# A change to a kernel

A Trainium2 kernel in raw Bass. Each change is traced through the code before it is run; then its result is given, and at the end why.

## The inputs

The reference program's inputs, by name, type and shape:

~~~text
x: float32 [12500, 32]
src: int32 [400000]
dst: int32 [400000]
edge_attr_3: float32 [400000, 3]
edge_attr_32: float32 [400000, 32]
edge_attr_4: float32 [400000, 4]
edge_attr_5: float32 [400000, 5]
edge_attr_8: float32 [400000, 8]
edge_weight1: float32 [400000, 1]
L0_gnn_W1: float32 [32, 64]
L0_gnn_b1: float32 [64]
L0_gnn_W2: float32 [64, 256]
L0_gnn_b2: float32 [256]
L0_gnn_si_w0: float32 [8, 8]
L0_gnn_si_w1: float32 [8, 8]
L1_gnn_W: float32 [6, 8, 8]
L2_gnn_W1: float32 [32, 64]
L2_gnn_b1: float32 [64]
L2_gnn_W2: float32 [64, 32]
L2_gnn_b2: float32 [32]
L3_gnn_W1: float32 [8, 64]
L3_gnn_b1: float32 [64]
L3_gnn_W2: float32 [64, 64]
L3_gnn_b2: float32 [64]
L3_gnn_W3: float32 [64, 256]
L3_gnn_b3: float32 [256]
L3_gnn_Ws: float32 [8, 8]
L3_gnn_Wv: float32 [8, 8]
~~~

## The kernel

This version passes the check below. Parts that the changes do not touch are left out, as marked.

~~~python
from contextlib import ExitStack
import concourse.bass as bass
import numpy as np
from concourse import mybir
F32 = mybir.dt.float32
I32 = mybir.dt.int32
U32 = mybir.dt.uint32
BF16 = mybir.dt.bfloat16
ALU = mybir.AluOpType
ACT = mybir.ActivationFunctionType
AX = mybir.AxisListType.X
DVE_ONLY = [mybir.EngineType.DVE]
NODES, EDGES, FEAT, MUL = 12500, 400000, 32, 8
P = 128
TILES = 5
BLOCK = TILES * P
SLOTS = 4
REAL_BLOCKS = EDGES // BLOCK
TURNS = -(-REAL_BLOCKS // SLOTS)
# ... lines 20 to 26 stand in the diff
SUPER = REAL_BLOCKS // SUPERS
STILES = SUPER * TILES
COVERED = 124
BY_CELL = COVERED * SUPER
ROWS_UNTIL = 12
BY_ROW = ROWS_UNTIL // 2
ROW_SLOTS = 2
FOUR = 4
CAP = 64
WIDTHS = ((28, 56), (56, 108), (84, 152), (COVERED, 216))
DSTS = WIDTHS[-1][1]
BINS = 100
PARTS = 3
SAME = 4
QUAD = 4
CELL_TILES = BINS * CAP // P
# ... lines 43 to 51 left out
HID = 64
WPATHS = 4 * MUL * MUL
HARM = 9
OUTER = 4 * FEAT + 5 * 3 * MUL
OCH = 125
NT = 125
NODE_TILES = NODES // NT
# ... lines 59 to 63 left out
V_V = 3 * MUL * MUL // 2
MSG = MUL + V_V + 3 * MUL
LO_SPLIT = REAL_BLOCKS // 125
def edge_order(a, fill=0):
    a = np.concatenate([a, np.full((BLOCKS * BLOCK - EDGES,) + a.shape[1:], fill, a.dtype)])
    a = a.reshape((BLOCKS, TILES, P) + a.shape[1:])
    a = np.moveaxis(a, 1, 2)
    return np.ascontiguousarray(np.concatenate([a, a[:SLOTS]]))
def edge_major(a):
    a = np.concatenate([a, np.zeros((BLOCKS * BLOCK - EDGES, a.shape[1]), a.dtype)])
    a = np.moveaxis(a.reshape(BLOCKS, BLOCK, -1), 1, 2)
# ... lines 75 to 84 left out
    b, n, _ = blocks.shape
    return np.ascontiguousarray(blocks.reshape(b, n, 2, HALF).transpose(0, 2, 1, 3)).reshape(b, 2 * n, HALF)
def message_sums():
    m = np.zeros((MSG, FEAT), np.float32)
# ... lines 89 to 150 left out
def build(nc, a, out):
    with ExitStack() as ctx:
        dram = lambda name, shape, dt: nc.dram_tensor(name, shape, dt, kind="Internal").ap()
        sb = lambda name, shape, dt=F32: ctx.enter_context(nc.sbuf_tensor(name, shape, dt))
        x1, x3 = (dram(f"x_after_{n}", [NODES, FEAT], F32) for n in ("weighted0", "convolved"))
        u1, u2 = (dram(f"conv_rows_{n}", [NODES, FEAT], F32) for n in (1, 2))
        lo_row = dram("lowest_target", [1, BLOCKS], F32)
# ... lines 158 to 161 left out
        k = {
            "nc": nc,
            "local": sb("local", [P, BLOCKS, TILES]),
            "iota0": sb("iota0", [P, WINDOW]),
            "lo": sb("lo", [1, BLOCKS]),
# ... lines 167 to 188 left out
        with ExitStack() as conv:
            held = lambda name, shape, dt: conv.enter_context(nc.sbuf_tensor(name, shape, dt))
            k["rest"] = held("rest", [P, BLOCKS, TILES], F32)
# ... lines 192 to 205 left out
def setup(nc, a, k, lo_row, span_row, self_w, self_scale):
    with ExitStack() as ctx:
        sb = lambda name, shape, dt=F32: ctx.enter_context(nc.sbuf_tensor(name, shape, dt))
        sem = lambda name: ctx.enter_context(nc.semaphore(name))
        by_block = sb("by_block", [125, LO_SPLIT, BLOCK], I32)
        by_block_f = sb("by_block_f", [125, LO_SPLIT, BLOCK])
        by_lane = sb("by_lane", [P, BLOCKS * TILES], I32)
# ... lines 213 to 216 left out
        none = sb("none", [1, BLOCKS - REAL_BLOCKS])
        lo_all = sb("lo_all", [P, BLOCKS])
# ... lines 219 to 229 left out
        with nc.Block() as block:
            @block.sync
            def _(sp):
                sp.dma_start(by_block[:, :, :], a["dst"].rearrange("(p b e) -> p b e", b=LO_SPLIT, e=BLOCK))\
# ... lines 234 to 242 left out
                sp.dma_start(lo_row[0:1, 0:REAL_BLOCKS].rearrange("o (p b) -> (o p) b", b=LO_SPLIT), lowest[:, :])\
                  .then_inc(lo_stored, 16)
                sp.dma_start(lo_row[0:1, REAL_BLOCKS:BLOCKS], none[:, :]).then_inc(lo_stored, 16)
# ... lines 246 to 248 left out
                sp.dma_start(lo_all[:, :], lo_row.broadcast_to([P, BLOCKS])).then_inc(lo_loaded, 16)
# ... lines 250 to 252 left out
            def _(pool):
# ... lines 254 to 257 left out
                pool.iota(k["iota0"][:, :], pattern=[[1, WINDOW]], base=0, channel_multiplier=0,
# ... lines 259 to 276 left out
            def _(act):
                for g, ps in enumerate(own_ps):
                    first, last = g * QUAD * QUAD, min((g + 1) * QUAD * QUAD, NODE_TILES)
                    act.wait_ge(own_mixed, g + 1)
                    nc.scalar.activation(k["u"][0:NT, first:last, :].rearrange("p j f -> p (j f)"),
                                         ps[:, 0:(last - first) * FEAT], ACT.Copy).then_inc(own_copied, 1)
                act.wait_ge(own_copied, len(own_ps))
            @block.vector
            def _(dve):
# ... lines 286 to 306 left out
                dve.tensor_tensor(k["local"][:, :, :], k["local"][:, :, :],
                                  lo_all[:, :, None].broadcast_to([P, BLOCKS, TILES]), ALU.subtract)\
# ... lines 309 to 313 left out
                by_super = lo_all[:, 0:REAL_BLOCKS].rearrange("p (s b) -> p s b", b=SUPER)
# ... lines 315 to 326 left out
def hold(engine, sem, value, passed):
    engine.wait_ge(sem, value)
    engine.sem_inc(passed, 1)
class Turns:
    def __init__(self, engine, k):
        self.engine = engine
        self.passes = engine.value_load(k["passes"][0:1, 0:1], min_val=0, max_val=NODES) // WINDOW + 1
    def flat(self):
        return self.engine.Fori(0, self.passes * TURNS, 1)
def load_blocks(sp, k, loads, used, loaded, ended):
    def fill(slot, block):
        for dst, src in loads:
            sp.dma_start(dst[slot], src(block)).then_inc(loaded[slot], 16)
# ... lines 340 to 342 left out
    with sp.Fori(0, turns.passes, 1) as p:
        with sp.Fori(0, TURNS, 1) as i:
            for s in range(SLOTS):
                sp.wait_ge(used, (p * TURNS + i) * SLOTS + s + 1)
                fill(s, i * SLOTS + (SLOTS + s))
    for s in range(SLOTS):
        hold(sp, loaded[s], (turns.passes * TURNS + 1) * (16 * len(loads)), ended)
# ... lines 350 to 358 left out
class Windows:
    def __init__(self, dve, k, iota, base_f, base, stepped, parts, lead=1, blocks=BLOCKS):
        self.dve, self.k, self.iota, self.base_f, self.base, self.stepped = dve, k, iota, base_f, base, stepped
        self.lead = lead
        if parts is None:
            dve.sem_inc(stepped, 1)
        else:
            dve.memset(k["acc"][0:parts[0], 0:parts[1], :], 0.0).then_inc(stepped, 1)
        dve.tensor_copy(iota[:, :], k["iota0"][:, :]).then_inc(stepped, 1)
        dve.memset(base_f[:, :], float(NODES)).then_inc(stepped, 1)
        dve.wait_ge(stepped, 3)
        dve.tensor_copy(base_f[:, lead:lead + blocks], k["lo"][:, 0:blocks]).then_inc(stepped, 1)
        dve.wait_ge(stepped, 4)
        dve.tensor_copy(base[:, :], base_f[:, :]).then_inc(stepped, 1)
        dve.wait_ge(stepped, 5)
    def next_window(self, p):
        dve = self.dve
        dve.tensor_scalar(self.iota[:, :], self.iota[:, :], float(WINDOW), None, ALU.add).then_inc(self.stepped, 1)
        dve.tensor_scalar(self.base_f[:, :], self.base_f[:, :], float(WINDOW), float(NODES), ALU.add, ALU.min)\
           .then_inc(self.stepped, 1)
        dve.wait_ge(self.stepped, p * 3 + 7)
        dve.tensor_copy(self.base[:, :], self.base_f[:, :]).then_inc(self.stepped, 1)
        dve.wait_ge(self.stepped, p * 3 + 8)
    def bases(self, at, count=SLOTS):
        return nc_values(self.k["nc"], self.base[0:1, bass.ds(at, count)])
    def one_hot(self, dst, block, local="local"):
        return self.dve.tensor_tensor(
            dst[:, :, :], self.iota[:, None, :].broadcast_to([P, TILES, WINDOW]),
            self.k[local][:, bass.ds(block, 1), :].rearrange("p b t -> p (b t)")[:, :, None]
            .broadcast_to([P, TILES, WINDOW]), ALU.is_equal)
def nc_values(nc, row):
    return nc.values_load_multi_w_load_instructions(row, engines=DVE_ONLY, min_val=0, max_val=NODES)[1]
def weighted_edges(nc, a, k, name, table, feats, fan_in, weights, biases, func):
    deep = len(weights) == 3
    halves = 2 if deep else 1
    fan_rows = halves * fan_in
    with ExitStack() as ctx:
        sb = lambda n, shape, dt=F32: ctx.enter_context(nc.sbuf_tensor(f"{name}_{n}", shape, dt))
        sem = lambda n: ctx.enter_context(nc.semaphore(f"{name}_{n}"))
        ring = lambda n, shape, dt=F32: [sb(f"{n}{s}", shape, dt) for s in range(SLOTS)]
        psum = lambda n, shape: ctx.enter_context(nc.psum_tensor(f"{name}_{n}_ps", shape, F32))
        idx, feat, sh = ring("idx", [P, TILES], I32), ring("feat", [fan_rows, BLOCK // halves]), ring("sh", [P, TILES, 4])
        rows, onehot, prod = ring("rows", [P, TILES, FEAT]), ring("onehot", [P, TILES, WINDOW]), ring("prod", [P, TILES, MSG])
        hidden = ring("hidden", [P, BLOCK])
        first = sb("first", [P, HALF])
        w_in, w_mid, w_out = sb("w_in", [fan_rows, halves * HID]), sb("w_mid", [P, 2, HID]), sb("w_out", [P, WPATHS])
        b_in, b_mid = sb("b_in", [halves * HID, 1]), sb("b_mid", [HID, 1])
        iota = sb("iota", [P, WINDOW])
        base_f, base = sb("base_f", [1, BEHIND + BLOCKS]), sb("base", [1, BEHIND + BLOCKS], I32)
        vsh = sb("vsh", [P, TILES, MUL, 3])
        scaled_pair = [sb(f"scaled{s}", [P, TILES, MUL + FEAT]) for s in range(2)]
        to_s = sb("to_s", [P, TILES, MUL, 2 * MUL])
        s_v = sb("s_v", [P, TILES, MUL, MUL])
        v_v = sb("v_v", [P, TILES, 3 * MUL, MUL])
        sums = sb("sums", [P, TILES, MUL])
        banks = [psum("weights0", [P, 3 * 512]), psum("weights1", [P, 3 * 512])]
        hid_ps = psum("hid", [P, 512])
        win_ps = psum("win", [P, 512])
        loaded, gathered = [sem(f"loaded{s}") for s in range(SLOTS)], [sem(f"gathered{s}") for s in range(SLOTS)]
        fed = [sem(f"fed{s}") for s in range(SLOTS)]
# ... lines 419 to 424 stand in the diff
        PARAMS = 16 * (4 if not deep else 9)
        PER_BLOCK = 3 if deep else 2
# ... lines 427 to 433 stand in the diff
                sp.wait_ge(ones, ZEROED)
                for h in range(halves):
                    sp.dma_start(w_in[h * fan_in:(h + 1) * fan_in, h * HID:(h + 1) * HID], a[weights[0]]).then_inc(params, 16)
                    sp.dma_start(b_in[h * HID:(h + 1) * HID, :], a[biases[0]].rearrange("(h o) -> h o", o=1))\
                      .then_inc(params, 16)
                if deep:
                    for h in range(2):
                        sp.dma_start(w_mid[h * HID:(h + 1) * HID, h, :], a[weights[1]]).then_inc(params, 16)
                    sp.dma_start(b_mid[:, :], a[biases[1]].rearrange("(h o) -> h o", o=1)).then_inc(params, 16)
                sp.dma_start(w_out[0:HID, :], a[weights[-1]]).then_inc(params, 16)
                sp.dma_start(w_out[HID:HID + 1, :], a[biases[-1]].rearrange("(o n) -> o n", o=1)).then_inc(params, 16)
# ... lines 445 to 454 left out
                for s in range(EARLY):
                    sp.wait_ge(pre_ready, s * PER_BLOCK + LAST_FEED)
                    feed(s, 0 * SLOTS + (SLOTS + s))
                with sp.Fori(0, turns.passes, 1) as p:
                    with sp.Fori(0, TURNS - 1, 1) as i:
                        for s in range(SLOTS):
                            n = (p * TURNS + i) * SLOTS + s
                            sp.wait_ge(pre_ready, (n + EARLY) * PER_BLOCK + LAST_FEED)
                            feed((s + EARLY) % SLOTS, i * SLOTS + (SLOTS + s + EARLY))
                            sp.wait_ge(msg_ready, n + 1)
                            fill(s, i * SLOTS + (SLOTS + s))
                    for s in range(SLOTS):
                        n = (p * TURNS + (TURNS - 1)) * SLOTS + s
                        sp.wait_ge(pre_ready, (n + EARLY) * PER_BLOCK + LAST_FEED)
                        feed((s + EARLY) % SLOTS, 0 * SLOTS + (s + EARLY))
                        sp.wait_ge(msg_ready, n + 1)
                        fill(s, 0 * SLOTS + s)
                for s in range(SLOTS):
                    hold(sp, loaded[s], (turns.passes * TURNS + 1) * 32, ended)
                    hold(sp, fed[s], (turns.passes * TURNS + (1 + (s < EARLY))) * 16, ended)
# ... lines 475 to 477 left out
            @block.tensor
            def _(pe):
                def hidden_mm(b, slot, u):
                    if isinstance(b, int) and b * PER_BLOCK + u == 0:
                        pe.wait_ge(params, PARAMS)
                    else:
                        hold(pe, hidden_ready, b * PER_BLOCK + u, held)
                    if deep and u > 0:
                        mm = pe.matmul(hid_ps[0:HID, 0:HALF], w_mid[:, u - 1, :], first[:, :], start=True, stop=True)
                    else:
# ... lines 488 to 533 stand in the diff
                    for u in range(PER_BLOCK):
                        act.wait_ge(pre_ready, b * PER_BLOCK + u + 1)
                        if deep and u == 0:
                            step = nc.scalar.activation(first[:, :], hid_ps[:, 0:HALF], func, bias=b_in[:, 0:1])
                        else:
                            half = u - 1 if deep else u
                            step = nc.scalar.activation(
                                hidden[slot][0:HID, half * HALF:(half + 1) * HALF], hid_ps[0:HID, 0:HALF], func,
                                bias=(b_mid if deep else b_in)[:, 0:1])
# ... lines 543 to 553 stand in the diff
                    dve.memset(hidden[s][HID:, :], 0.0).then_inc(ones, 1)
# ... lines 555 to 560 stand in the diff
                dve.wait_ge(params, PARAMS)
                dots = w_out[0:HID + 1, 0:2 * MUL * MUL].rearrange("h (o q i) -> h o q i", q=2, i=MUL)[:, :, 0, :]
                dve.tensor_scalar(dots, dots, float(1 / np.sqrt(3.0)), None, ALU.mult).then_inc(ones, 1)
# ... lines 564 to 577 stand in the diff
                        for s in range(SLOTS):
                            n = g * SLOTS + s
                            x, h, scaled = rows[s], sh[s], scaled_pair[s % 2]
                            harm = h[:, :, 1:4][:, :, None, :].broadcast_to([P, TILES, MUL, 3])
                            vecs = x[:, :, MUL:].rearrange("p t (i m) -> p t i m", m=3)
                            win.one_hot(onehot[s], i * SLOTS + s).then_inc(vec, 1)
                            dve.wait_ge(gathered[s], g * (16 * TILES) + 16 * TILES)
                            dve.wait_ge(loaded[s], g * 32 + 32)
                            dve.tensor_tensor(vsh[:, :, :, :], vecs, harm, ALU.mult).then_inc(vec, 1)
                            dve.tensor_tensor(scaled[:, :, MUL:], x[:, :, :],
                                              h[:, :, 0:1].broadcast_to([P, TILES, FEAT]), ALU.mult)\
                               .then_inc(rows_scaled, 1)
                            dve.wait_ge(w_ready, n + 1)
                            w = banks[s % 2][:, 0:TILES * WPATHS].rearrange("p (t n) -> p t n", t=TILES)
                            w_s = w[:, :, 0:2 * MUL * MUL].rearrange("p t (o i) -> p t o i", o=MUL)
                            w_sv = w[:, :, 2 * MUL * MUL:3 * MUL * MUL].rearrange("p t (o i) -> p t o i", o=MUL)
                            w_vv = w[:, :, 3 * MUL * MUL:].rearrange("p t (o i) -> p t o i", o=MUL)
                            dve.tensor_tensor(s_v[:, :, :, :], w_sv,
                                              x[:, :, None, 0:MUL].broadcast_to([P, TILES, MUL, MUL]), ALU.mult)
                            dve.wait_ge(vec, n * VEC + 2)
                            dve.tensor_reduce(scaled[:, :, 0:MUL], vsh[:, :, :, :], AX, ALU.add).then_inc(vec, 1)
                            dve.wait_ge(rows_scaled, n + 1)
                            for m in range(3):
                                v_m = scaled[:, :, 2 * MUL:].rearrange("p t (i m) -> p t m i", m=3)[:, :, m]
                                last = dve.tensor_tensor(
                                    v_v[:, :, m * MUL:(m + 1) * MUL, :], w_vv,
                                    v_m[:, :, None, :].broadcast_to([P, TILES, MUL, MUL]), ALU.mult)
                            last.then_inc(vec, 1)
                            dve.wait_ge(vec, n * VEC + 3)
                            dve.tensor_tensor(to_s[:, :, :, :], w_s,
                                              scaled[:, :, None, 0:2 * MUL].broadcast_to([P, TILES, MUL, 2 * MUL]),
                                              ALU.mult).then_inc(w_used, 1)
                            if s == 0:
                                bases = win.bases(i * SLOTS)
                            dve.wait_ge(w_used, n + 3)
                            dve.tensor_reduce(sums[:, :, :], s_v[:, :, :, :], AX, ALU.add).then_inc(vec, 1)
                            dve.tensor_reduce(prod[s][:, :, 0:MUL], to_s[:, :, :, :], AX, ALU.add)
# ... lines 615 to 628 stand in the diff
def coupled_edges(nc, a, k, table, cells, targets):
    with ExitStack() as ctx:
        sb = lambda n, shape, dt=F32: ctx.enter_context(nc.sbuf_tensor(f"coupled_{n}", shape, dt))
        sems = []
        sem = lambda n: sems.append(nc.alloc_semaphore(f"coupled_{n}")) or sems[-1]
        ring = lambda n, shape, dt=F32: [sb(f"{n}{s}", shape, dt) for s in range(DEEP)]
        bank = lambda n: ctx.enter_context(nc.psum_tensor(f"coupled_{n}", [P, 512], F32))
        idx, sh = ring("idx", [P, TILES], I32), ring("sh", [P, TILES, HARM])
        rows, onehot = ring("rows", [P, TILES, FEAT]), ring("onehot", [P, TILES, WINDOW])
        prod = ring("prod", [P, TILES, 2 * OCH])
        numbers_ps, place_ps = bank("numbers"), bank("place")
        iota, bin_of, rank = numbers_ps[:, 0:WINDOW], numbers_ps[:, P:P + STILES], numbers_ps[:, 2 * P:2 * P + STILES]
        BANK_OF = (0, 1, 0, 1, 2)
        harm_banks, win_banks = [bank(f"harm{b}") for b in range(3)], [bank(f"win{b}") for b in range(3)]
        harm = [harm_banks[b][:, 0:TILES * HARM] for b in BANK_OF]
        win_ps = [win_banks[b] for b in BANK_OF]
        base_f, base = sb("base_f", [1, LAG + REAL_BLOCKS]), sb("base", [1, LAG + REAL_BLOCKS], I32)
        loaded, gathered = [sem(f"loaded{s}") for s in range(DEEP)], [sem(f"gathered{s}") for s in range(DEEP)]
        msg_ready, spread, summed, stepped, ones = sem("msg_ready"), sem("spread"), sem("summed"), sem("stepped"), sem("ones")
        started, ended, harm_ready = sem("started"), sem("ended"), sem("harm_ready")
        ONES = 2 * DEEP + 3
        AT, LATER = STILES * BINS, STILES * (BINS + 2 * CAP)
# ... lines 651 to 653 left out
        at = spare[:, AT:LATER].rearrange("p (t c r) -> p t c r", c=2, r=CAP)
# ... lines 655 to 658 left out
        earlier, same_bin = sb("earlier", [P, P], BF16), sb("same_bin", [BINS, BINS], BF16)
        src_i = sb("src_i", [P, STILES], I32)
        src_f, src_row, src1 = (sb(n, [P, STILES]) for n in ("src_f", "src_row", "src1"))
        same, ahead, before, far = (sb(n, [P, STILES]) for n in ("same", "ahead", "before", "far"))
        dst1 = sb("dst1", [P, SUPER, TILES])
        cell, dst = sb("cell", [BINS, 2, CAP], BF16), sb("dst", [P, CELL_TILES, SAME], BF16)
# ... lines 665 to 672 left out
        with nc.Block() as block:
            @block.sync
            def _(sp):
# ... lines 676 to 685 left out
                def store_dst(i, turn):
                    sp.wait_ge(dst_copied, turn + 2)
                    sp.dma_start(targets[bass.ds(i, 1)].rearrange("o p c -> (o p) c"),
                                 dst[:, :, :].rearrange("p t c -> p (t c)")).then_inc(dst_stored, 16)
                def round_of(g, i, following):
                    n = g * DEEP + DEEP
                    sp.wait_ge(msg_ready, n + 1)
                    fill(0, following * DEEP)
                    sp.wait_ge(msg_ready, n + 2)
# ... lines 695 to 698 left out
                    sp.wait_ge(msg_ready, n + 3)
                    fill(2, following * DEEP + 2)
                    store_dst(i, g)
                    for s in range(3, DEEP):
                        sp.wait_ge(msg_ready, n + (s + 1))
# ... lines 704 to 733 left out
            def _(pe):
                def scatter(g, s):
                    pe.wait_ge(msg_ready, g * DEEP + (s + 1 + DEEP))
                    for c in range(2):
                        for t in range(TILES):
                            mm = pe.matmul(win_ps[s][0:OCH, c * WINDOW:(c + 1) * WINDOW],
                                           prod[s][:, t, c * OCH:(c + 1) * OCH], onehot[s][:, t, :],
                                           start=(t == 0), stop=(t == TILES - 1))
                    mm.then_inc(spread, 1)
                def place(g):
                    pe.wait_ge(at_ready, g + 1)
                    pe.wait_ge(copied, g + 1)
                    for t in range(STILES):
                        mm = pe.matmul(cell_ps, in_bin[:, t, :], at[:, t, :, :].rearrange("p c r -> p (c r)"),
# ... lines 748 to 764 left out
                pe.sem_inc(spread, LAG)
                pe.sem_inc(turned, 1)
                pe.wait_ge(ones, ONES)
# ... lines 768 to 779 left out
            def _(act):
                def harmonics(g, s):
                    act.wait_ge(loaded[s], g * 32 + 32)
                    act.wait_ge(msg_ready, g * DEEP + s + (DEEP + 1 - BEFORE[s]))
# ... lines 784 to 791 left out
                def copy_dst(g):
                    act.wait_ge(turned, g + 2)
                    act.wait_ge(dst_stored, g * 16 + 16)
                    nc.scalar.activation(dst[:, :, :], dst_ps[:, :, None].broadcast_to([P, CELL_TILES, SAME]), ACT.Copy)\
                      .then_inc(dst_copied, 1)
                def numbers_at_rank(g):
                    act.wait_ge(rank_ready, g + 1)
                    dst1_flat = dst1[:, :, :].rearrange("p b t -> p (b t)")
                    for t in range(STILES):
                        nc.scalar.activation(at[:, t, 0, :], at_rank[:, t, :], ACT.Copy, scale=src1[:, t:t + 1])
                        last = nc.scalar.activation(at[:, t, 1, :], at_rank[:, t, :], ACT.Copy,
                                                    scale=dst1_flat[:, t:t + 1])
                    last.then_inc(at_ready, 1)
                passes = Turns(act, k).passes
                act.sem_inc(msg_ready, DEEP)
                act.sem_inc(copied, 1)
                act.sem_inc(dst_copied, 1)
                act.sem_inc(cell_stored, 16)
                act.sem_inc(dst_stored, 16)
                act.wait_ge(set_up, 1)
                act.sem_inc(at_ready, 1)
# ... lines 813 to 825 left out
            def _(dve):
                for s in range(DEEP):
                    dve.memset(prod[s][:, :, OUTER:OUTER + 1], 1.0).then_inc(ones, 1)
                    dve.memset(prod[s][:, :, OUTER + 1:], 0.0).then_inc(ones, 1)
                for some in win_banks:
                    dve.memset(some[:, 0:2 * WINDOW], 0.0).then_inc(ones, 1)
# ... lines 832 to 837 left out
                win = Windows(dve, k, iota, base_f, base, stepped, (P, 2), LAG, REAL_BLOCKS)
                dve.wait_ge(ones, ONES)
                dve.wait_ge(step, ONCE)
                dve.sem_inc(set_up, 1)
                dve.sem_inc(summed, 1)
                passes = Turns(dve, k).passes
                def add_window(spread_to, adds, s, at):
                    dve.wait_ge(spread, spread_to)
                    dve.wait_ge(summed, adds + 1)
                    dst = k["acc"][0:OCH, :, bass.ds(at, WINDOW)]
                    dve.tensor_tensor(dst, dst, win_ps[s][0:OCH, 0:2 * WINDOW].rearrange("p (c w) -> p c w", c=2),
                                      ALU.add).then_inc(summed, 1)
# ... lines 850 to 876 left out
                def ranks_of_super(g, i):
                    base = g * STEPS + ONCE
                    tiles = [P, STILES, CAP]
# ... lines 880 to 895 left out
                    dve.tensor_tensor(at_rank[:, :, :], k["from0"][:, None, 0:CAP].broadcast_to(tiles),
                                      rank[:, :, None].broadcast_to(tiles), ALU.is_equal).then_inc(rank_ready, 1)
                    dve.tensor_scalar(k["covered"][:, bass.ds(i, 1), :].rearrange("p o t -> p (o t)"), rank[:, :],
                                      float(CAP), -GONE, ALU.is_lt, ALU.mult).then_inc(step, 1)
                with dve.Fori(0, passes, 1) as p:
                    with dve.Fori(0, ROUNDS, 1) as i:
                        g = p * ROUNDS + i
                        for s in range(DEEP):
                            n = g * DEEP + s
                            x, h = rows[s], harm[s].rearrange("p (t c) -> p t c", t=TILES)
                            if s == 0:
                                bases = win.bases(i * DEEP, DEEP)
                            win.one_hot(onehot[s], i * DEEP + s)
                            add_window(n + 1, n + p * LAG, (s - LAG) % DEEP, bases[s])
                            dve.wait_ge(gathered[s], g * (16 * TILES) + 16 * TILES)
                            dve.wait_ge(harm_ready, n + 1)
                            dve.tensor_tensor(
                                prod[s][:, :, 0:4 * FEAT].rearrange("p t (c f) -> p t c f", c=4),
                                h[:, :, 0:4][:, :, :, None].broadcast_to([P, TILES, 4, FEAT]),
                                x[:, :, None, :].broadcast_to([P, TILES, 4, FEAT]), ALU.mult)
                            dve.tensor_tensor(
                                prod[s][:, :, 4 * FEAT:OUTER].rearrange("p t (c f) -> p t c f", c=5),
                                h[:, :, 4:9][:, :, :, None].broadcast_to([P, TILES, 5, 3 * MUL]),
                                x[:, :, None, MUL:].broadcast_to([P, TILES, 5, 3 * MUL]), ALU.mult)\
                                .then_inc(msg_ready, 1)
# ... lines 921 to 924 left out
                    last = win.bases(REAL_BLOCKS, LAG)
                    for j in range(LAG):
                        add_window((p + 1) * REAL_BLOCKS + j + 1, (p + 1) * REAL_BLOCKS + p * LAG + j,
                                   (j - LAG) % DEEP, last[j])
                    win.next_window(p)
        nc.clear_and_free_semaphores(sems)
        nc.all_engine_barrier()
class Rest:
    def __init__(self, engine, k):
        self.passes = engine.value_load(k["rest_passes"][0:1, 0:1], min_val=0, max_val=NODES) // WINDOW + 1
        self.turns = engine.value_load(k["rest_turns"][0:1, 0:1], min_val=1, max_val=TURNS)
def count_rest(nc, k, missed_row):
    with ExitStack() as ctx:
        sb = lambda n, shape, dt=F32: ctx.enter_context(nc.sbuf_tensor(f"missed_{n}", shape, dt))
        sems = []
        sem = lambda n: sems.append(nc.alloc_semaphore(f"missed_{n}")) or sems[-1]
        flags = sb("flags", [P, REAL_BLOCKS, TILES])
# ... lines 942 to 944 left out
        with nc.Block() as block:
# ... lines 946 to 953 left out
            def _(dve):
                dve.tensor_copy(k["rest"][:, REAL_BLOCKS:, :], k["local"][:, REAL_BLOCKS:, :]).then_inc(step, 1)
                dve.tensor_scalar(widest_f[:, :], k["passes"][:, :], 0.0, None, ALU.add).then_inc(step, 1)
                dve.tensor_scalar(flags[:, BY_CELL:, :], k["local"][:, BY_CELL:REAL_BLOCKS, :], float(WINDOW), -GONE,
# ... lines 958 to 962 left out
                dve.tensor_tensor(k["rest"][:, BY_CELL:REAL_BLOCKS, :], k["local"][:, BY_CELL:REAL_BLOCKS, :],
                                  flags[:, BY_CELL:, :], ALU.add).then_inc(step, 1)
                dve.wait_ge(step, 5)
                dve.tensor_scalar(flags[:, :, :], k["rest"][:, 0:REAL_BLOCKS, :], -GONE / 2, None, ALU.is_gt)\
# ... lines 967 to 974 left out
                dve.tensor_scalar(turns_f[:, :], total[:, :], float(TURNS - 1), 1.0, ALU.mult, ALU.add).then_inc(step, 1)
# ... lines 976 to 1004 left out
def cell_sweep(nc, a, k, name, cells, targets, table):
    with ExitStack() as ctx:
        sb = lambda n, shape, dt=F32: ctx.enter_context(nc.sbuf_tensor(f"{name}_{n}", shape, dt))
        sems = []
        sem = lambda n: sems.append(nc.alloc_semaphore(f"{name}_{n}")) or sems[-1]
        psum = lambda n, shape: ctx.enter_context(nc.psum_tensor(f"{name}_{n}_ps", shape, F32))
# ... lines 1011 to 1017 left out
        rows_ps = [psum(f"rows{b}", [P, 512]) for b in range(PACKS // 2)]
        sum_ps = pair(psum, "sum", [P, 512])
        src_loaded = [sem(f"src_loaded{h}") for h in range(2)]
        params, zeroed, numbered = sem("params"), sem("zeroed"), pair(lambda n, _: sem(n), "numbered", None)
        current = pair(lambda n, shape: sb(n, shape, BF16), "current", [P, HALF_TILES, SAME])
        row_ready, dst_ready = sem("row_ready"), sem("dst_ready")
        gathered, copied, spread, summed = sem("gathered"), sem("copied"), sem("spread"), sem("summed")
        HALF_PACKS = PACKS // 2
        idx = sb("idx", [P, BY_ROW, TILES], I32)
        onehot = pair(sb, "onehot", [P, TILES, WINDOW])
        fetched = [sb(f"fetched{q}", [P, TILES, FEAT]) for q in range(ROW_SLOTS)]
        win_ps = psum("win", [P, 512])
# ... lines 1030 to 1032 left out
        REAL_ROW = REAL_BLOCKS - BY_CELL
# ... lines 1034 to 1043 left out
        with nc.Block() as block:
# ... lines 1045 to 1080 left out
            def _(pe):
# ... lines 1082 to 1092 left out
                def scatter(n, g, width):
                    h, b = g // HALF_PACKS, g % HALF_PACKS
                    if g % HALF_PACKS == 0:
                        pe.wait_ge(dst_ready, n * 2 + h + 1)
                        pe.wait_ge(summed, n * 2 + h + 1)
# ... lines 1098 to 1102 left out
                    mm.then_inc(spread, 1)
                def spread_rows(i, q):
# ... lines 1105 to 1107 left out
                    for t in range(TILES):
                        mm = pe.matmul(win_ps[0:FEAT, 0:WINDOW], fetched[q][:, t, :], onehot[q][:, t, :],
                                       start=(t == 0), stop=(t == TILES - 1))
                    mm.then_inc(win_spread, 1)
                def supers(i, width, with_rows, last):
                    for s in range(FOUR):
                        n = i * FOUR + s
                        for g in range(PACKS):
                            if not (last and s == FOUR - 1 and g + AHEAD >= PACKS):
# ... lines 1117 to 1120 left out
                pe.sem_inc(gathered, PACKS)
                pe.sem_inc(spread, PACKS)
                pe.wait_ge(zeroed, 1 + PACKS // 2)
# ... lines 1124 to 1127 left out
            def _(act):
                act.sem_inc(copied, HALF_PACKS)
                with act.Fori(0, COVERED, 1) as n:
                    for g in range(PACKS):
                        b = g % HALF_PACKS
                        act.wait_ge(gathered, n * PACKS + g + 1 + PACKS)
                        act.wait_ge(spread, n * PACKS + g + 1 + HALF_PACKS)
# ... lines 1135 to 1138 left out
            def _(dve):
                dve.memset(idx[:, REAL_ROW:, :], 0).then_inc(padded, 1)
                dve.memset(k["acc"][:, 0, :], 0.0).then_inc(zeroed, 1)
                for b in range(PACKS // 2):
                    dve.memset(rows[b][:, :, wide:], 0.0).then_inc(zeroed, 1)
                dve.sem_inc(summed, 2)
                dve.wait_ge(zeroed, 1 + PACKS // 2)
                def half(n, h, width):
# ... lines 1147 to 1150 left out
                    dve.wait_ge(spread, n * PACKS + (h + 1) * HALF_PACKS)
# ... lines 1152 to 1157 left out
                def add(n, h, at, width):
                    dve.wait_ge(spread, n * PACKS + (h + 1) * HALF_PACKS + PACKS)
                    dve.wait_ge(summed, n * 2 + h + 2)
                    dst = k["acc"][:, 0, bass.ds(at, width)]
                    dve.tensor_tensor(dst, dst, sum_ps[h][0:PARTS * FEAT, 0:width], ALU.add).then_inc(summed, 1)
                def one_hot(j, q):
                    rows = k["local"][:, bass.ds(j + BY_CELL, 1), :].rearrange("p b t -> p (b t)")
                    wide_hot = [P, TILES, WINDOW]
                    dve.tensor_tensor(onehot[q][:, :, :], k["iota0"][:, None, :].broadcast_to(wide_hot),
                                      rows[:, :, None].broadcast_to(wide_hot), ALU.is_equal).then_inc(hot, 1)
                def add_rows(n, j, at):
                    dve.wait_ge(win_spread, j + 1)
                    dve.wait_ge(summed, n * 2 + 4)
                    dst = k["acc"][0:FEAT, 0, bass.ds(at, WINDOW)]
                    dve.tensor_tensor(dst, dst, win_ps[0:FEAT, 0:WINDOW], ALU.add).then_inc(win_added, 1)
                def super_of(n, width, next_width, j=None, q=0, rows_before=BY_ROW):
                    row = j is not None
                    if row:
                        one_hot(j, q)
                    half(n, 1, width)
                    at = nc_values(nc, k["add_at"][0:1, bass.ds(n, 1), 0:1 + row].rearrange("o n c -> o (n c)"))
                    dve.wait_ge(win_added, rows_before + 1)
                    add(n, 0, at[0], width)
                    if next_width is not None:
                        half(n + 1, 0, next_width)
                    add(n, 1, at[0], width)
                    if row:
                        add_rows(n, j, at[1])
# ... lines 1186 to 1196 left out
                dve.sem_inc(win_added, 1)
                half(0, 0, WIDTHS[0][1])
                for part, (first, until, width) in enumerate(segments()):
                    last = WIDTHS[part + 1][1] if until < COVERED else None
# ... lines 1201 to 1204 left out
                    supers(until // FOUR - 1, width, until <= ROWS_UNTIL, last)
        nc.clear_and_free_semaphores(sems)
        nc.all_engine_barrier()
def conv_edges(nc, a, k, name, table):
    with ExitStack() as ctx:
        sb = lambda n, shape, dt=F32: ctx.enter_context(nc.sbuf_tensor(f"{name}_{n}", shape, dt))
        sem = lambda n: ctx.enter_context(nc.semaphore(f"{name}_{n}"))
        ring = lambda n, shape, dt=F32: [sb(f"{n}{s}", shape, dt) for s in range(SLOTS)]
        idx = ring("idx", [P, TILES], I32)
        rows, onehot = ring("rows", [P, TILES, FEAT]), ring("onehot", [P, TILES, WINDOW])
        iota, base_f, base = sb("iota", [P, WINDOW]), sb("base_f", [1, BLOCKS + SLOTS]), sb("base", [1, BLOCKS + SLOTS], I32)
        win_ps = [ctx.enter_context(nc.psum_tensor(f"{name}_win{b}", [P, 512], F32)) for b in range(2)]
        loaded, gathered = [sem(f"loaded{s}") for s in range(SLOTS)], [sem(f"gathered{s}") for s in range(SLOTS)]
        msg_ready, spread, summed, stepped = sem("msg_ready"), sem("spread"), sem("summed"), sem("stepped")
        started, ended = sem("started"), sem("ended")
        with nc.Block() as block:
            @block.sync
            def _(sp):
# ... lines 1223 to 1227 left out
                with sp.Fori(0, rest.passes, 1) as p:
                    with sp.Fori(0, rest.turns, 1) as i:
                        for s in range(SLOTS):
                            sp.wait_ge(spread, (p * TURNS + i) * SLOTS + s + 1)
                            fill(s, i * SLOTS + (SLOTS + s))
                for s in range(SLOTS):
                    hold(sp, loaded[s], (rest.passes - 1) * (16 * TURNS) + (rest.turns + 1) * 16, ended)
            @block.gpsimd
            def _(pool):
                rest = Rest(pool, k)
                with pool.Fori(0, rest.passes, 1) as p:
                    with pool.Fori(0, rest.turns, 1) as i:
                        for s in range(SLOTS):
                            hold(pool, loaded[s], (p * TURNS + i + 1) * 16, started)
# ... lines 1242 to 1247 left out
            def _(pe):
                rest = Rest(pe, k)
                with pe.Fori(0, rest.passes, 1) as p:
                    with pe.Fori(0, rest.turns, 1) as i:
                        g = p * TURNS + i
                        for s in range(SLOTS):
                            n = g * SLOTS + s
                            if s == 0:
                                pe.wait_ge(summed, n + 1)
                            else:
                                pe.wait_ge(summed, n)
                            pe.wait_ge(msg_ready, n + 1)
                            pe.wait_ge(gathered[s], g * (16 * TILES) + 16 * TILES)
                            for t in range(TILES):
                                mm = pe.matmul(win_ps[s % 2][0:FEAT, 0:WINDOW], rows[s][:, t, :], onehot[s][:, t, :],
                                               start=(t == 0), stop=(t == TILES - 1))
                            mm.then_inc(spread, 1)
            @block.vector
            def _(dve):
                win = Windows(dve, k, iota, base_f, base, stepped, None)
                dve.sem_inc(summed, 1)
                rest = Rest(dve, k)
                def add_window(n, s, at):
                    dve.wait_ge(summed, n + 1)
                    dve.wait_ge(spread, n + 1)
                    dst = k["acc"][0:FEAT, 0, bass.ds(at, WINDOW)]
                    dve.tensor_tensor(dst, dst, win_ps[s % 2][0:FEAT, 0:WINDOW], ALU.add).then_inc(summed, 1)
                with dve.Fori(0, rest.passes, 1) as p:
                    with dve.Fori(0, rest.turns, 1) as i:
                        g = p * TURNS + i
                        bases = win.bases(i * SLOTS + 1)
                        for s in range(SLOTS):
                            n = g * SLOTS + s
                            win.one_hot(onehot[s], i * SLOTS + s, "rest").then_inc(msg_ready, 1)
                            if s > 0:
                                add_window(n - 1, s - 1, bases[s - 1])
                        add_window(g * SLOTS + (SLOTS - 1), SLOTS - 1, bases[SLOTS - 1])
                    win.next_window(p)
# ... lines 1286 to 1292 left out
def node_phase(nc, name):
    ctx = ExitStack()
    sb = lambda n, shape, dt=F32: ctx.enter_context(nc.sbuf_tensor(f"{name}_{n}", shape, dt))
    sem = lambda n: ctx.enter_context(nc.semaphore(f"{name}_{n}"))
    psum = lambda n, shape: ctx.enter_context(nc.psum_tensor(f"{name}_{n}_ps", shape, F32))
    return ctx, sb, sem, psum
LEAD = 2
def groups(engine):
    with engine.Fori(0, GROUPS // 2, 1) as turn:
        for slot in range(2):
            yield turn * 2 + slot, slot
# ... lines 1304 to 1310 left out
    for g, _ in groups(sp):
# ... lines 1312 to 1342 left out
def weighted_nodes(nc, a, k, name, table, agg_scale):
    ctx, sb, sem, psum = node_phase(nc, f"{name}_nodes")
    with ctx:
        sums, ends = pair(sb, "sums", [MSG, GROUP, NT]), sb("ends", [MSG, FEAT])
        b = norm_buffers(sb)
        y_ps = pair(psum, "y", [NT, 512])
# ... lines 1349 to 1351 left out
        with nc.Block() as block:
# ... lines 1353 to 1357 left out
            def _(pe):
                pe.sem_inc(mixed, LEAD)
# ... lines 1360 to 1368 left out
            def _(act):
                def copies(g, s):
                    return nc.scalar.activation(sums[s][:, :, :], acc_columns(k, MSG, 0, g), ACT.Copy)
# ... lines 1372 to 1378 left out
            def _(dve):
                dve.sem_inc(done, LEAD * STEPS)
# ... lines 1381 to 1389 left out
def coupled_nodes(nc, a, k, u_table):
    ctx, sb, sem, psum = node_phase(nc, "coupled_nodes")
    with ctx:
# ... lines 1393 to 1396 left out
        y_ps = pair(psum, "y", [NT, 512])
# ... lines 1398 to 1400 left out
        with nc.Block() as block:
# ... lines 1402 to 1407 left out
            def _(pe):
                pe.sem_inc(mixed, LEAD)
# ... lines 1410 to 1432 left out
            def _(dve):
                dve.sem_inc(done, LEAD * STEPS)
# ... lines 1435 to 1448 left out
def conv1_nodes(nc, a, k, u_table):
    ctx, sb, sem, psum = node_phase(nc, "conv1_nodes")
    with ctx:
# ... lines 1452 to 1454 left out
        agg_ps, o_ps = psum("agg", [NT, 512]), psum("o", [NT, 512])
        zt_ps, h_ps = psum("zt", [P, 512]), [psum(f"h{e}", [P, 512]) for e in range(2)]
# ... lines 1457 to 1462 left out
        with nc.Block() as block:
# ... lines 1464 to 1479 left out
            def _(pe):
# ... lines 1481 to 1488 left out
                def turn(g):
# ... lines 1490 to 1492 left out
                    for c, tiles in enumerate(quads()):
                        rows = tiles * FEAT
                        mm = pe.transpose(zt_ps[0:rows, c * P:c * P + NT],
                                          z[:, c * QUAD:c * QUAD + tiles, :].rearrange("p q f -> p (q f)"),
                                          k["ident"][0:NT, 0:NT])
                    mm.then_inc(turned, 1)
                def first_layer(g):
# ... lines 1500 to 1502 left out
                    for e, n in enumerate(PAIRS):
                        half = slice(e * 2 * FEAT, (e + 1) * 2 * FEAT)
                        mm = pe.matmul(h_ps[e][:, 0:n * NT], w1[half, :], zt[half, 0:n, :].rearrange("p c n -> p (c n)"),
                                       start=True, stop=True)
                    mm.then_inc(pre_ready, 1)
                def second_layer(g):
# ... lines 1509 to 1511 left out
                    for e, n in enumerate(PAIRS):
                        for c in range(n):
                            at = (c * QUAD + e * 2) * FEAT
                            mm = pe.matmul(o_ps[:, at:at + 2 * FEAT], h[e][:, c, :], w2[:, :], start=True, stop=True)
# ... lines 1516 to 1575 left out
def conv2_nodes(nc, a, k, table, self_w, self_scale):
    ctx, sb, sem, psum = node_phase(nc, "conv2_nodes")
    with ctx:
# ... lines 1579 to 1590 left out
        with nc.Block() as block:
# ... lines 1592 to 1667 left out
            def _(dve):
                dve.sem_inc(done, LEAD * STEPS)
# ... lines 1670 to 1685 left out
def kernel(**inputs):
# ... lines 1687 to 1690 left out
    dst = np.concatenate([v["dst"], np.full(BLOCKS * BLOCK - EDGES, -1, v["dst"].dtype)])
# ... lines 1692 to 1720 left out
~~~

## The check

Each version is built for the chip and then run in the instruction-level simulator with its race detector on. The run must end, and the outputs must be finite and agree with the reference within bounds. A version can fail by a data race, a semaphore race, a deadlock, NaN or inf, wrong values, a read of memory that it has not written, or a refusal by the build. The simulator fills memory that was never written with NaN and refuses most reads of bytes that still belong to an earlier tile.

## Change 1, to the kernel above

~~~diff
--- before.py
+++ after.py
@@ -20,7 +20,9 @@
 BLOCKS = TURNS * SLOTS
 DEEP = 5
 LAG = 2
-BEHIND = 1
+STEADY = 384
+STEADY_SHALLOW, STEADY_DEEP = 6, 3
+BEHIND = 2
 ROUNDS = REAL_BLOCKS // DEEP
 WINDOW = 64
 SUPERS = 125
@@ -419,6 +421,8 @@
         params, ones = sem("params"), sem("ones")
         pre_ready, hidden_ready = sem("pre_ready"), sem("hidden_ready")
         w_ready, w_used = sem("w_ready"), sem("w_used")
+        steady = sb("steady", [P, STEADY], BF16)
+        idle_fill = STEADY_DEEP if deep else STEADY_SHALLOW
         vec, summed, msg_ready, rows_scaled = sem("vec"), sem("summed"), sem("msg_ready"), sem("rows_scaled")
         spread, stepped = sem("spread"), sem("stepped")
         started, ended, held, zeroed = sem("started"), sem("ended"), sem("held"), sem("zeroed")
@@ -427,7 +431,7 @@
         LAST_FEED = 1 if deep else 2
         EARLY = 3
         VEC = 5
-        ZEROED = SLOTS + 3
+        ZEROED = SLOTS + 4
         with nc.Block() as block:
             @block.sync
             def _(sp):
@@ -488,46 +492,53 @@
                         mm = pe.matmul(hid_ps[0:halves * HID, 0:HALF], w_in[:, :], feat[slot][:, u * HALF:(u + 1) * HALF],
                                        start=True, stop=True)
                     mm.then_inc(pre_ready, 1)
-                def weight_mm(b, slot, bank, tiles):
-                    for t in tiles:
-                        if t == 0:
-                            pe.wait_ge(hidden_ready, (b + 1) * PER_BLOCK)
-                            if not isinstance(b, int):
-                                pe.wait_ge(w_used, b + 1)
-                        mm = pe.matmul(banks[bank][:, t * WPATHS:(t + 1) * WPATHS],
-                                       hidden[slot][:, t * P:(t + 1) * P], w_out[:, :], start=True, stop=True)
-                        if t == TILES - 1:
-                            mm.then_inc(w_ready, 1)
-                def both(b_h, slot_h, turn_h, b_w, slot_w, bank_w):
+                def weight_gate(b):
+                    pe.wait_ge(hidden_ready, (b + 1) * PER_BLOCK)
+                    if not isinstance(b, int) or b >= 2:
+                        pe.wait_ge(w_used, b + 1)
+                def weight_mm(slot, bank, t):
+                    mm = pe.matmul(banks[bank][:, t * WPATHS:(t + 1) * WPATHS],
+                                   hidden[slot][:, t * P:(t + 1) * P], w_out[:, :], start=True, stop=True)
+                    if t == TILES - 1:
+                        mm.then_inc(w_ready, 1)
+                def keep_clock():
+                    for _ in range(idle_fill):
+                        pe.matmul(win_ps[:, P:P + STEADY], steady[:, 0:P], steady[:, :], start=True, stop=True)
+                def both(b_h, slot_h, turn_h, b_w, slot_w, bank_w, spread_of=None):
                     pe.wait_ge(fed[slot_h], turn_h * 16 + 16)
                     hidden_mm(b_h, slot_h, 0)
-                    weight_mm(b_w, slot_w, bank_w, [0, 1])
-                    hidden_mm(b_h, slot_h, 1)
-                    weight_mm(b_w, slot_w, bank_w, [2, 3])
-                    if deep:
-                        hidden_mm(b_h, slot_h, 2)
-                    weight_mm(b_w, slot_w, bank_w, [4])
+                    keep_clock()
+                    weight_gate(b_w)
+                    if spread_of is not None:
+                        n, s, p = spread_of
+                        pe.wait_ge(summed, n + p * BEHIND + 2)
+                        pe.wait_ge(msg_ready, n + 1)
+                    for t in range(TILES):
+                        weight_mm(slot_w, bank_w, t)
+                        if spread_of is not None:
+                            mm = pe.matmul(win_ps[0:MSG, s % 2 * WINDOW:(s % 2 + 1) * WINDOW],
+                                           prod[s][:, t, :], onehot[s][:, t, :],
+                                           start=(t == 0), stop=(t == TILES - 1))
+                            if t == TILES - 1:
+                                mm.then_inc(spread, 1)
+                        if t == 1:
+                            hidden_mm(b_h, slot_h, 1)
+                        if deep and t == 3:
+                            hidden_mm(b_h, slot_h, 2)
                 turns = Turns(pe, k)
                 pe.sem_inc(spread, BEHIND)
                 pe.wait_ge(ones, ZEROED + SLOTS + 1)
                 pe.wait_ge(fed[0], 16)
                 for u in range(PER_BLOCK):
                     hidden_mm(0, 0, u)
-                both(1, 1, 0, 0, 0, 0)
-                both(2, 2, 0, 1, 1, 1)
+                for b in range(3):
+                    both(b + 1, b + 1, 0, b, b, b % 2)
                 with pe.Fori(0, turns.passes, 1) as p:
                     with pe.Fori(0, TURNS, 1) as i:
                         g = p * TURNS + i
                         for s in range(SLOTS):
                             n = g * SLOTS + s
-                            both(n + 3, (s + 3) % SLOTS, g + (s + 3) // SLOTS, n + 2, (s + 2) % SLOTS, s % 2)
-                            pe.wait_ge(summed, n + p * BEHIND + 2)
-                            pe.wait_ge(msg_ready, n + 1)
-                            for t in range(TILES):
-                                mm = pe.matmul(win_ps[0:MSG, 0:WINDOW],
-                                               prod[s][:, t, :], onehot[s][:, t, :],
-                                               start=(t == 0), stop=(t == TILES - 1))
-                            mm.then_inc(spread, 1)
+                            both(n + 4, s, g + 1, n + 3, (s + 3) % SLOTS, (s + 3) % 2, (n, s, p))
             @block.scalar
             def _(act):
                 def block_act(b, slot):
@@ -543,11 +554,11 @@
                         step.then_inc(hidden_ready, 1)
                 turns = Turns(act, k)
                 act.wait_ge(params, PARAMS)
-                for s in range(3):
+                for s in range(SLOTS):
                     block_act(s, s)
                 with turns.flat() as g:
                     for s in range(SLOTS):
-                        block_act(g * SLOTS + s + 3, (s + 3) % SLOTS)
+                        block_act(g * SLOTS + s + SLOTS, s)
             @block.vector
             def _(dve):
                 for s in range(SLOTS):
@@ -555,6 +566,7 @@
                 dve.memset(w_out[HID:, :], 0.0).then_inc(ones, 1)
                 dve.memset(w_in[:, :], 0.0).then_inc(ones, 1)
                 dve.memset(w_mid[:, :, :], 0.0).then_inc(ones, 1)
+                dve.memset(steady[:, :], 1.0).then_inc(ones, 1)
                 dve.wait_ge(ones, ZEROED)
                 for s in range(SLOTS):
                     dve.memset(hidden[s][HID:HID + 1, :], 1.0).then_inc(ones, 1)
@@ -564,14 +576,14 @@
                 win = Windows(dve, k, iota, base_f, base, stepped, (P, 1), BEHIND)
                 dve.sem_inc(summed, 1)
                 dve.sem_inc(w_used, 2)
-                dve.memset(win_ps[:, 0:WINDOW], 0.0).then_inc(zeroed, 1)
+                dve.memset(win_ps[:, 0:BEHIND * WINDOW], 0.0).then_inc(zeroed, 1)
                 dve.wait_ge(zeroed, 1)
                 turns = Turns(dve, k)
-                def add_window(spread_to, adds, at):
+                def add_window(spread_to, adds, at, half):
                     dve.wait_ge(spread, spread_to)
                     dve.wait_ge(summed, adds + 1)
                     dst = k["acc"][:, 0, bass.ds(at, WINDOW)]
-                    dve.tensor_tensor(dst, dst, win_ps[:, 0:WINDOW], ALU.add).then_inc(summed, 1)
+                    dve.tensor_tensor(dst, dst, win_ps[:, half * WINDOW:(half + 1) * WINDOW], ALU.add).then_inc(summed, 1)
                 with dve.Fori(0, turns.passes, 1) as p:
                     with dve.Fori(0, TURNS, 1) as i:
                         g = p * TURNS + i
@@ -615,14 +627,14 @@
                             dve.tensor_tensor(
                                 prod[s][:, :, MUL:MUL + V_V].rearrange("p t (o i) -> p t o i", i=MUL // 2),
                                 v_v[:, :, :, 0:MUL // 2], v_v[:, :, :, MUL // 2:], ALU.add)
-                            add_window(n + 1, n + p * BEHIND, bases[s])
+                            add_window(n + 1, n + p * BEHIND, bases[s], s % BEHIND)
                             dve.wait_ge(vec, n * VEC + 5)
                             dve.tensor_tensor(prod[s][:, :, MUL + V_V:].rearrange("p t (o m) -> p t o m", m=3),
                                               sums[:, :, :, None].broadcast_to([P, TILES, MUL, 3]), harm,
                                               ALU.mult).then_inc(msg_ready, 1)
                     last = win.bases(BLOCKS, BEHIND)
                     for j in range(BEHIND):
-                        add_window((p + 1) * BLOCKS + j + 1, (p + 1) * BLOCKS + p * BEHIND + j, last[j])
+                        add_window((p + 1) * BLOCKS + j + 1, (p + 1) * BLOCKS + p * BEHIND + j, last[j], j)
                     win.next_window(p)
 def one(src, b, to="b p t -> p (b t)"):
     return src[bass.ds(b, 1)].rearrange(to)
~~~

### Trace

1. The hunks in order.
- Constants: STEADY = 384, fill counts 6 and 3, BEHIND 1 to 2. This widens `base_f` and `base` by one int or float and moves the `lead` of `Windows`.
- New SBUF tile `steady` [128, 384] BF16, and `idle_fill`.
- ZEROED becomes SLOTS + 4.
- PE: `weight_gate`, a new `weight_mm`, `keep_clock` writing `win_ps[:, 128:512]`, `both` with the spread matmuls folded in, a three-trip prologue, and loop arguments n + 4 and n + 3 in place of n + 3 and n + 2.
- ACT: four blocks ahead instead of three.
- DVE: memset of `steady`, a wider memset of `win_ps`, and `add_window` with a half argument, also in the tail adds.

2. Setup counts. `ones` receives SLOTS memsets of `hidden`, then `w_out`, `w_in`, `w_mid` and `steady`: 4 + 4 = 8 = ZEROED. Next come four row memsets and `dots`, giving 13. PE waits for `ZEROED + SLOTS + 1` = 13 before its first matmul, so `steady` is written before `keep_clock` reads it. Its operands are BF16 from SBUF and its output is fp32, 384 columns from 128 to 511, inside one bank. Legal.

3. Does `keep_clock` damage an open accumulation? Its `start=True` clears the bits of the whole `win_ps` bank (the Trainium skill, PSUM page: only bits are cleared, not data). In `both` it stands before the `for t in range(TILES)` group. Inside the group only `weight_mm` (weights banks) and `hidden_mm` (`hid_ps`) intervene. The group in `win_ps` is intact, and columns 0 to 127 keep their data.

4. Feeding of features. Prologue hidden blocks are 0, then 1, 2, 3, with `fed[slot] >= 16`. At n = 0, `both(4, 0, 1, ...)` waits `fed[0] >= 32`, met by the EARLY feed of slot 0 after block 0. At n = 3, slot 3 needs 32. The sync loop's first trip supplies it after `pre_ready` 3 * PER_BLOCK + LAST_FEED, and the prologue reaches that with block 3. At the last n of all, g + 1 = T gives (T + 1) * 16, which the final hold on `fed[3]` also expects. No block here.

5. ACT and `hidden`. ACT does blocks 0 to 3, then g * 4 + s + 4; PE issues the same blocks. Block n + 4 goes into `hidden[n % 4]`, read earlier by the weights of block n. `hidden_mm(n + 4, 0)` is issued after the weights of n + 2, and the TensorE page says matmuls complete in program order, so its increment implies that those reads ended. Ordered.

6. Operand rings on DVE. Block n + 4 rewrites `onehot[s]` and `prod[s]`. DVE has by then passed block n + 3's `wait_ge(spread, n + 4)`. With the initial 2, that means real spreads 0 to n + 1 are complete. Closed by that wait.

7. Do spread and add share the bank at one time? `spread` starts at 2 and `summed` at 1. PE's spread n waits `summed >= n + 2` (pass 0), so adds 0 to n are done. Add n + 1 waits `spread >= n + 2`, so only spreads 0 to n - 1 are done. Spread n (half n % 2) and add n + 1 (the other half) have no order between them, and both touch the one `win_ps` bank. Their bytes differ. Before the change, BEHIND = 1 made add n + 1 wait for spread n. The PSUM page says a TensorE write and a VectorE read in one bank and quadrant at once raise `PSUM_COLLISION`, disjoint columns included. `keep_clock` has the same exposure, since it runs before the `summed` wait. This is a bank hazard; whether it is met depends on timing overlap, or on a detector that orders by bank.

8. Correct bytes in the halves: spread n writes half s % 2, and add m in the loop reads half s % 2, holding spread m - 2. The parity matches because SLOTS is even. The tail adds j = 0, 1 read halves 0 and 1, which hold spreads BLOCKS - 2 and BLOCKS - 1; BLOCKS is even. Values agree.

9. The weight gate, first trips. `w_used` starts at 2 (`dve.sem_inc(w_used, 2)`), and DVE block m raises it to m + 3 at `to_s`. The line `dve.wait_ge(w_used, n + 3)` just after agrees with one increment per block. Prologue b = 0, 1 skip the wait. b = 2 waits for 3, met when DVE block 0 reaches `to_s`, for which `w_ready >= 1` suffices. In the loop at n = 0, b = 3 waits for 4: DVE block 1 must reach `to_s`. DVE block 0's add waits `spread >= 1` (already 2) and block 1 needs `w_ready >= 2`, so it gets there.

10. Middle trip, n = 100: the gate for b = 103 waits for 104, which DVE block 101 supplies. DVE block 100's add waits `spread >= 101`, which means real spread 98, issued on trip 98. Block 101 needs the weights of 101, also from trip 98. Progress holds.

11. Last trip of pass 0. EDGES / BLOCK = 625 real blocks, TURNS = 157, BLOCKS = 628, so n = 627. `both(631, 3, 157, 630, 2, 0, (627, 3, 0))` calls `weight_gate(630)`, which waits `w_used >= 631`. DVE blocks 0 to 627 raise it to 627 + 3 = 630. The 631st count has to come from DVE block 628, the first of a following pass.

12. Can DVE reach block 628? After block 627 it runs the tail adds. At j = 1 it waits `spread >= 628 + 2` = 630, which needs all 628 real spreads. Spread 627 stands in `both` after the gate: `weight_gate(b_w)` precedes the loop with the win matmuls. PE waits for 631 on `w_used` while DVE waits for 630 on `spread`, which is at 629. If pass 0 is the only pass, no block 628 exists at all. Before the change the last weight block was n + 2 = 629, its wait was 630, and DVE had supplied exactly that.

13. Could another line raise `w_used`? The DVE loop body is printed whole, with one `.then_inc(w_used, 1)`. Lines 445 to 454 and 475 to 477 (sync and whatever follows) are left out, but any extra count there would already have loosened the bank guard. The printed lines give none.

14. Weighing. The circular wait at the end of the first pass is certain on every schedule, in shallow and deep calls alike. The bank overlap of step 7 could be reported earlier in the run if the detector counts unordered accesses to one bank, but it rests on overlap or on that rule. No wrong value or unwritten read was found. The forecast is a hang: PE held at the `w_used` gate, DVE at the tail `spread` wait, with the bank conflict as the main alternative.

Verdict before the run: it deadlocks (chance of passing: 4 in 100).

### Result

The version failed with a data race.

~~~text
PsumBankConflict: PSUM bank conflict (core 0): DVE WRITE(weighted0_win_ps) and the earlier PE WRITE(weighted0_win_ps) both use PSUM bank 7, partitions 0-31, and nothing orders them: the earlier instruction is PE instruction #47 and engine DVE is only synchronized with PE instructions through #25.
Prior Instruction I-581 :  PE Matmult out=[dt.float32@weighted0_win_ps_set+128:[[512, 128], [1, 384]]] in=[dt.bfloat16@weighted0_steady_set:[[384, 128], [1, 384]], dt.bfloat16@weighted0_steady_set:[[384, 128], [1, 128]]] start_tensor_calc=True stop_tensor_calc=True tile_size=(128, 128) tile_position=(0, 0) 
Current Instruction I-915 : DVE Memset out=[dt.float32@weighted0_win_ps_set:[[512, 128], [1, 128]]] mode=Const constant=0  update:S[weighted0_zeroed]++1
~~~

## Trying a fix

The message pairs the DVE memset of `win_ps` columns 0 to 127 (I-915) with a `keep_clock` matmul on columns 128 to 511 (I-581, PE #47); DVE is ordered only through PE #25. Both use bank 7. PE fills after `ones` reaches 13, while DVE still has `Windows` and the memset to issue, so the new filler set this off. Step 7 found the same sharing between fills, spreads and adds; steps 11 and 12 found a deadlock that also needs mending. The repair must keep DVE off the filler's bank; the patch tried here will also separate the two windows by bank, and let the last spread precede any wait for block 628. All eight banks are allocated, but each weights triple uses 1280 of 1536 columns; its tail can hold one window, ordered by the weights' own handshake.

~~~diff
--- before.py
+++ after.py
@@ -424,4 +424,5 @@
         steady = sb("steady", [P, STEADY], BF16)
         idle_fill = STEADY_DEEP if deep else STEADY_SHALLOW
+        sum_cols = [w[:, TILES * WPATHS:TILES * WPATHS + WINDOW] for w in banks]
         vec, summed, msg_ready, rows_scaled = sem("vec"), sem("summed"), sem("msg_ready"), sem("rows_scaled")
         spread, stepped = sem("spread"), sem("stepped")
@@ -515,11 +516,11 @@
                         pe.wait_ge(msg_ready, n + 1)
                     for t in range(TILES):
-                        weight_mm(slot_w, bank_w, t)
                         if spread_of is not None:
-                            mm = pe.matmul(win_ps[0:MSG, s % 2 * WINDOW:(s % 2 + 1) * WINDOW],
+                            mm = pe.matmul(sum_cols[bank_w][0:MSG, :],
                                            prod[s][:, t, :], onehot[s][:, t, :],
                                            start=(t == 0), stop=(t == TILES - 1))
                             if t == TILES - 1:
                                 mm.then_inc(spread, 1)
+                        weight_mm(slot_w, bank_w, t)
                         if t == 1:
                             hidden_mm(b_h, slot_h, 1)
@@ -529,9 +530,13 @@
                 pe.sem_inc(spread, BEHIND)
                 pe.wait_ge(ones, ZEROED + SLOTS + 1)
+                pe.wait_ge(zeroed, 2)
                 pe.wait_ge(fed[0], 16)
                 for u in range(PER_BLOCK):
                     hidden_mm(0, 0, u)
-                for b in range(3):
+                for b in range(2):
                     both(b + 1, b + 1, 0, b, b, b % 2)
+                pe.wait_ge(fed[3], 16)
+                for u in range(PER_BLOCK):
+                    hidden_mm(3, 3, u)
                 with pe.Fori(0, turns.passes, 1) as p:
                     with pe.Fori(0, TURNS, 1) as i:
@@ -539,5 +544,5 @@
                         for s in range(SLOTS):
                             n = g * SLOTS + s
-                            both(n + 4, s, g + 1, n + 3, (s + 3) % SLOTS, (s + 3) % 2, (n, s, p))
+                            both(n + 4, s, g + 1, n + 2, (s + 2) % SLOTS, s % 2, (n, s, p))
             @block.scalar
             def _(act):
@@ -577,12 +582,14 @@
                 dve.sem_inc(summed, 1)
                 dve.sem_inc(w_used, 2)
-                dve.memset(win_ps[:, 0:BEHIND * WINDOW], 0.0).then_inc(zeroed, 1)
-                dve.wait_ge(zeroed, 1)
+                for cols in sum_cols:
+                    dve.memset(cols, 0.0).then_inc(zeroed, 1)
+                dve.wait_ge(zeroed, 2)
                 turns = Turns(dve, k)
                 def add_window(spread_to, adds, at, half):
+                    dve.wait_ge(w_ready, spread_to)
                     dve.wait_ge(spread, spread_to)
                     dve.wait_ge(summed, adds + 1)
                     dst = k["acc"][:, 0, bass.ds(at, WINDOW)]
-                    dve.tensor_tensor(dst, dst, win_ps[:, half * WINDOW:(half + 1) * WINDOW], ALU.add).then_inc(summed, 1)
+                    dve.tensor_tensor(dst, dst, sum_cols[half], ALU.add).then_inc(summed, 1)
                 with dve.Fori(0, turns.passes, 1) as p:
                     with dve.Fori(0, TURNS, 1) as i:
~~~

Bank 7 now serves PE fills only. Spread n shares its bank with weights n + 2, after add n and block n's message; the last weight matmul follows the closed spread group, so `w_ready` covers both. At n = 627 the gate needs 630, which DVE block 627 supplies. `zeroed` orders the memsets ahead of PE. Hidden blocks stay four ahead. Remaining risks are a use of `zeroed` in an omitted line, a feature-feed count and the detector's view of the shared weights bank. Chance of passing: 83 in 100.

The patched version passed the check.

The run confirms a version in which the build, race detector and outputs agree; it was not run on a chip, and no hunk was tested alone. The patch cures the sharing and keeps the fills and two windows. Weights go back from n + 3 to n + 2 ahead. "The repair must keep DVE off the filler's bank" is too strong: a wait ordering each DVE access against the fills and spreads would also do.

## Why change 1 failed

The rule is on the PSUM page of the Trainium skill: accesses by two engines are kept apart by bank and quadrant, so disjoint columns do not help. Before the change, PE first wrote `win_ps` behind `pe.wait_ge(summed, n + p * BEHIND + 2)`, a count that needs DVE's first add, which follows the memset.

A run on a chip could go wrong too. The PSUM page says a TensorE write and a VectorE write in one bank and quadrant at once raise `PSUM_COLLISION`, and that the colliding VectorE write is mostly dropped. Whether these two overlap in time was not run.

The trace in hindsight. Step 7 reached the right rule and even said "`keep_clock` has the same exposure", but only about the adds of the loop. No step set the prologue's fill matmuls against the `win_ps` memset. Step 2 checked that `steady` is written first and said "inside one bank", without asking who else touches that bank. `dve.wait_ge(zeroed, 1)` on DVE, with no printed PE wait on `zeroed`, would have shown the pair.

Step 14 then treated the conflict as resting on overlap or on a detector's rule, and ranked it behind the hang. The message objects because "nothing orders them", and this pair comes at the start of the phase, long before the end of a pass.

The hang of steps 11 to 13 recounts correctly but comes later, and no run showed it. The patched version lacks it: trip 627 issues the weights of block 629, whose gate of 630 DVE block 627 has met, so spread 627 can be issued for the tail adds. The loop overlap of step 7 is gone too: spread n and add n + 1 use different banks, and the `summed` wait puts add n before PE rewrites its bank.

To carry over. When filler matmuls are added to a PSUM bank already in use, list every access by the other engines to that bank in the 32-partition quadrants that the fillers write, the setup memset included, and find the wait that orders each one; disjoint columns do not separate them.
